# Conditioned expert layer with shared and routed parts, then a GRU

A Trainium2 kernel in raw Bass, and a series of changes to it. Each change is traced through the code, then its result is given.

The kernel runs in phases, each a Block of engine streams: `tokens` transposes x and forms router logits, `turned_weights` and `experts` run once for the shared and once for the routed experts, `input_shares` computes the GRU's input products, and `gru`, `all_settled` and `step_by_step` produce and check the recurrence. In `experts` SP loads each of eight tiles into `x_cols` and `base`, PE multiplies operands split into high and low parts, ACT applies the nonlinearity, and DVE adds the result into `base`, which SP stores back to DRAM. On-chip memory is reused between phases: `raw` holds weight units first and the routed call's `plain` later, and the routed `hi` and `lo` take the bytes of the shared weights and `plain`. Semaphores order the engines and DMAs within a phase; DMAs still in flight at its end are covered by count waits such as those on `x_loaded`, `shared_stored` and `x1_stored`.

## The inputs

The reference program's inputs, by name, type and shape:

~~~text
x: float32 [2, 2048, 512]
cond_1024: float32 [2, 512]
L0_cond_router_w: float32 [8, 512]
L0_cond_router_t_w: float32 [8, 512]
L0_cond_router_bias: float32 [8]
L0_cond_sw1: float32 [1024, 512]
L0_cond_sw3: float32 [1024, 512]
L0_cond_sw2: float32 [512, 1024]
L0_cond_rw1: float32 [8, 256, 512]
L0_cond_rw2: float32 [8, 512, 256]
L1_cond_W_z: float32 [512, 512]
L1_cond_U_z: float32 [512, 512]
L1_cond_C_z: float32 [512, 512]
L1_cond_b_z: float32 [512]
L1_cond_W_r: float32 [512, 512]
L1_cond_U_r: float32 [512, 512]
L1_cond_C_r: float32 [512, 512]
L1_cond_b_r: float32 [512]
L1_cond_W: float32 [512, 512]
L1_cond_U: float32 [512, 512]
L1_cond_C: float32 [512, 512]
L1_cond_b: float32 [512]
~~~

## The kernel

This version passes the check below. Parts that the changes do not touch are left out, as marked.

~~~python
from contextlib import ExitStack
import concourse.bass as bass
from concourse import mybir
ALU = mybir.AluOpType
ACT = mybir.ActivationFunctionType
AX = mybir.AxisListType
F32 = mybir.dt.float32
F32R = mybir.dt.float32r
F16 = mybir.dt.float16
BF16 = mybir.dt.bfloat16
I32 = mybir.dt.int32
P = 128
D = 512
KD = D // P
B = 2
T = 2048
TILE = 512
TILES = B * T // TILE
TT = TILE // P
BLOCKS = B * T // P
E = 8
HS = 1024
HR = 256
TOP_K = 2
EPS = 1e-9
SCALE = 1.0 / 3.0
PARTS = 3
NONE = -3.0e38
CH = 128
CHUNKS = T // CH
PER_TILE = TILE // CH
TURNS = 7
COARSE = 3
FINE = 3
LATE = TURNS - 1 - FINE
LOW = 2048.0
R, Z, C = range(3)
ROW = CH + 2
CHECKS = 2 * LATE + 1
BOUNDS = [KD * CH * x * x for x in [1e-3] * (2 * LATE) + [1e-6]]
class Shared:
    pass
def constants(nc, ctx, g):
    sb = lambda n, s, d: ctx.enter_context(nc.sbuf_tensor(n, s, d))
# ... lines 45 to 50 left out
    g.made = ctx.enter_context(nc.semaphore("constants_made"))
    with nc.Block() as block:
        @block.gpsimd
        def _(pool):
            nc.gpsimd.memset(g.ident[:], 0.0).then_inc(g.made, 1)
            nc.gpsimd.memset(g.ident_b[:], 0.0).then_inc(g.made, 1)
            nc.gpsimd.memset(g.select[:], 0.0).then_inc(g.made, 1)
            nc.gpsimd.memset(g.ones[:], 1.0).then_inc(g.made, 1)
            pool.wait_ge(g.made, 4)
            for t in (g.ident, g.ident_b):
                nc.gpsimd.affine_select(out=t[:], in_=t[:], compare_op=ALU.not_equal, fill=1.0, base=0,
                                        pattern=[[-1, P]], channel_multiplier=1).then_inc(g.made, 1)
            for q in range(PARTS):
                nc.gpsimd.affine_select(out=g.select[:], in_=g.select[:], compare_op=ALU.not_equal, fill=1.0,
                                        base=-q * E, pattern=[[-1, E], [0, P]], channel_multiplier=1
                                        ).then_inc(g.made, 1)
                pool.wait_ge(g.made, 7 + q)
def tokens(nc, g, x, cond, router_w, router_t_w, router_bias, conds, biases, ahead):
    with ExitStack() as ctx:
        sb = lambda n, s, d=F32: ctx.enter_context(nc.sbuf_tensor(n, s, d))
        ps = lambda n, s, d=F32: ctx.enter_context(nc.psum_tensor(n, s, d))
        sem = lambda n: ctx.enter_context(nc.semaphore(n))
# ... lines 73 to 101 left out
        with nc.Block() as block:
            @block.sync
            def _(sp):
                sp.dma_start(small[0:E, 0, :], router_w).then_inc(small_loaded, 16)
                sp.dma_start(small[0:E, 1, :], router_t_w).then_inc(small_loaded, 16)
                sp.dma_start(small[0:B, 2, :], cond).then_inc(small_loaded, 16)
                sp.dma_start(bias[:, 0, :], router_bias.partition_broadcast(P)).then_inc(small_loaded, 16)
                for q in range(2):
                    sp.dma_start(x_rows[q][:], x_v[q]).then_inc(x_loaded[q], 16)
                    sp.sem_inc(x_stored[q], 16)
                for c in range(3):
                    sp.dma_start(c_raw[:, c], conds[c].rearrange("(k p) n -> p k n", p=P)).then_inc(c_loaded, 16)
                    sp.dma_start(c_bias[0:1, c, :], biases[c].rearrange("(a n) -> a n", a=1)).then_inc(c_loaded, 16)
                with sp.Fori(0, half_tiles) as pair:
                    for q in range(2):
                        sp.wait_ge(cols_v, 2 * (2 * pair + q) + 4)
                        sp.wait_ge(cols_a, 2 * (2 * pair + q) + 4)
                        sp.dma_start(x_rows[q][:], x_v[(2 * pair + (2 + q)) % TILES]).then_inc(x_loaded[q], 16)
                        sp.dma_start(g.x_t[2 * pair + q], x_cols[q][:]).then_inc(x_stored[q], 16)
                ahead(sp)
                for q in range(2):
                    sp.wait_ge(x_stored[q], 16 * (half_tiles + 1))
                    sp.wait_ge(x_loaded[q], 16 * (half_tiles + 1))
            @block.tensor
            def _(pe):
# ... lines 127 to 138 left out
                with pe.Fori(0, half_tiles) as pair:
                    for q in range(2):
                        tile = 2 * pair + q
                        pe.wait_ge(x_loaded[q], 16 * (pair + 1))
                        for a in range(TT):
                            if a == 0:
# ... lines 145 to 157 left out
                        last.then_inc(logits_done, 1)
                pe.wait_ge(logits_kept, TILES + 2)
                for i in range(BLOCKS):
                    last = nc.tensor.transpose(turned[0][:, :, :].rearrange("p k q -> p (k q)")[:, i * E:(i + 1) * E],
# ... lines 162 to 187 left out
            def _(act):
                act.sem_inc(cols_a, 2)
                nc.scalar.activation(score[:, 0, 0:1], g.ones[:, 0:1], ACT.Sigmoid)
                with act.Fori(0, half_tiles) as pair:
                    for q in range(2):
                        act.wait_ge(x_stored[q], 16 * (pair + 1))
                        for a in (2, 3):
                            act.wait_ge(x_turned, TT * (2 * pair + q) + a + 1)
                            nc.scalar.activation(x_cols[q][:, :, a * P:(a + 1) * P], turned[a][:], ACT.Copy
                                                 ).then_inc(cols_a, 1)
                act.wait_ge(logits_turned, 1)
                nc.scalar.activation(score[:].rearrange("p i e -> p (i e)"),
                                     turned[0][:, :, :].rearrange("p k q -> p (k q)")[:, 0:BLOCKS * E], ACT.Sigmoid
                                     ).then_inc(scored, 1)
                for c in range(3):
                    act.wait_ge(rows_done, c + 1)
                    nc.scalar.activation(rows[:, c, :], turned[1 + c][0:B, :, :].rearrange("b k q -> b (k q)"),
                                         ACT.Copy).then_inc(rows_kept, 1)
                act.wait_ge(rows_done, 4)
                nc.scalar.activation(g.gate_bias[:].rearrange("p c m b -> p (c m b)"), turned[1][:, 0, 0:3 * KD * B],
                                     ACT.Copy)
            @block.vector
            def _(dve):
# ... lines 211 to 219 left out
                for b in range(B):
                    with dve.Fori(b * half_tiles // B, (b + 1) * half_tiles // B) as pair:
                        for q in range(2):
# ... lines 223 to 228 left out
                            nc.vector.tensor_scalar(logits[:, bass.ds((2 * pair + q) * TILE, TILE)], logits_p[q][:],
                                                    t_bias[:, b:b + 1], None, ALU.add).then_inc(logits_kept, 1)
                count = [0]
                def in_turn(ins):
# ... lines 233 to 269 left out
GROUP = 8
RAW = 16
def load_units(eng, raw, views, first, loaded):
    for u, view in enumerate(views, first):
        eng.dma_start(raw[:, u % RAW], view).then_inc(loaded[u // GROUP], 16)
def first_tile(nc, ctx, plain, tag):
    first = Shared()
    first.x_cols = plain[:, 0:KD]
    first.x_hi, first.x_lo = [ctx.enter_context(nc.sbuf_tensor(n + tag, [P, KD, TILE], F32R)) for n in ("x_hi", "x_lo")]
    first.loaded, first.hi_done, first.split = [ctx.enter_context(nc.semaphore(n + tag)) for n in (
        "x_loaded", "x_hi_done", "x_split")]
    return first
def tile_high(nc, act, first, i):
    act.wait_ge(first.loaded, 16 * (i + 1))
    for k in range(KD):
        nc.scalar.activation(first.x_hi[:, k, :], first.x_cols[:, k, :], ACT.Copy).then_inc(first.hi_done, 1)
def tile_low(nc, dve, first, i):
    for k in range(KD):
        dve.wait_ge(first.hi_done, KD * i + k + 1)
        ins = nc.vector.tensor_tensor(first.x_lo[:, k, :], first.x_cols[:, k, :], first.x_hi[:, k, :].bitcast(F32),
                                      ALU.subtract)
    ins.then_inc(first.split, 1)
def turned_weights(nc, g, raw, views, loaded, hi, lo, first, base_stored, tag):
    with ExitStack() as ctx:
        sem = lambda n: ctx.enter_context(nc.semaphore(n + tag))
        banks = 8
        blocks = [ctx.enter_context(nc.psum_tensor(f"blocks{q}{tag}", [P, 4 * P], F32)) for q in range(banks)]
        turned, hi_done, lo_done = sem("raw_turned"), sem("hi_done"), sem("lo_done")
        units = range(len(views))
        with nc.Block() as block:
            @block.sync
            def _(sp):
                if base_stored is None:
                    sp.dma_start(first.x_cols, g.x_t[0]).then_inc(first.loaded, 16)
                for u in units[RAW:]:
                    sp.wait_ge(turned, u - RAW + 1)
                    load_units(sp, raw, [views[u]], u, loaded)
                if base_stored is not None:
                    sp.wait_ge(turned, RAW + KD)
                    sp.dma_start(first.x_cols, g.x_t[0]).then_inc(first.loaded, 16)
                    sp.wait_ge(base_stored, 16 * (TILES + 1))
            @block.tensor
            def _(pe):
                for u in units:
                    if u % GROUP == 0:
                        pe.wait_ge(loaded[u // GROUP], 16 * GROUP)
                    if u >= banks:
                        pe.wait_ge(lo_done, u - banks + 1)
                    for k in range(4):
                        last = nc.tensor.transpose(blocks[u % banks][:, k * P:(k + 1) * P], raw[:, u % RAW, k, :],
                                                   g.ident[:])
                    last.then_inc(turned, 1)
            @block.scalar
            def _(act):
                for u in units:
                    if u == banks and base_stored is not None:
                        act.wait_ge(base_stored, 16 * (TILES + 1))
                    act.wait_ge(turned, u + 1)
                    nc.scalar.activation(hi[:, u, :], blocks[u % banks][:], ACT.Copy).then_inc(hi_done, 1)
                tile_high(nc, act, first, 0)
            @block.vector
            def _(dve):
                for u in units:
                    dve.wait_ge(hi_done, u + 1)
                    nc.vector.tensor_tensor(lo[:, u, :], blocks[u % banks][:], hi[:, u, :].bitcast(F32),
                                            ALU.subtract).then_inc(lo_done, 1)
                tile_low(nc, dve, first, 0)
PLAIN = 2 * KD + 4
def experts(nc, g, hi, lo, plain, first, blocks, gated, base_stored, ahead, tag):
    with ExitStack() as ctx:
        sb = lambda n, s, d=F32: ctx.enter_context(nc.sbuf_tensor(n + tag, s, d))
        ps = lambda n, s, d=F32: ctx.enter_context(nc.psum_tensor(n + tag, s, d))
        sem = lambda n: ctx.enter_context(nc.semaphore(n + tag))
        x_cols, base, x_hi, x_lo = first.x_cols, plain[:, KD:2 * KD], first.x_hi, first.x_lo
        bent, hidden = [[plain[:, 2 * KD + 2 * t + q] for q in range(2)] for t in range(2)]
        table_in = sb("table_in", [P, 1])
        hid_hi = [sb(f"hid_hi{q}", [P, TILE], F32R) for q in range(2)]
# ... lines 347 to 349 left out
        out = [ps(f"out{m}", [P, TILE]) for m in range(KD)]
        x_loaded, x_split = first.loaded, first.split
        up_done, factor_done = sem("up_done"), sem("factor_done")
        bent_done = sem("bent_done")
        hid_step, hid_split = sem("hid_step"), sem("hid_split")
        hid_used = sem("hid_used")
        out_done = sem("out_done")
        out_kept = sem("out_kept")
        base_loaded = sem("base_loaded")
        per = 1 if gated else HR // P
        down0 = 2 * blocks if gated else blocks
        with nc.Block() as block:
            @block.sync
            def _(sp):
                sp.sem_inc(base_stored, 16)
                ahead(sp)
                with sp.Fori(0, TILES) as i:
                    sp.wait_ge(base_stored, 16 * (i + 1))
                    sp.dma_start(base, (g.x_t if gated else g.shared)[i]).then_inc(base_loaded, 16)
                    sp.wait_ge(x_split, i + 1)
                    sp.dma_start(x_cols, g.x_t[(i + 1) % TILES]).then_inc(x_loaded, 16)
                    sp.wait_ge(out_kept, KD * (i + 2))
                    sp.dma_start((g.shared if gated else g.x1_t)[i], base).then_inc(base_stored, 16)
                sp.wait_ge(x_loaded, 16 * (TILES + 1))
            @block.tensor
            def _(pe):
                pe.sem_inc(hid_used, 2)
                def product(to, slots, columns, first=True, last=True):
                    for k, (slot, col) in enumerate(slots):
                        a_hi, a_lo = hi[:, slot, col:col + P], lo[:, slot, col:col + P]
                        b_hi, b_lo = columns(k)
                        nc.tensor.matmul(to, a_hi, b_hi, start=first and k == 0, stop=False)
                        nc.tensor.matmul(to, a_hi, b_lo, start=False, stop=False)
                        ins = nc.tensor.matmul(to, a_lo, b_hi, start=False, stop=last and k == len(slots) - 1)
                    return ins
                x_at = lambda k: (x_hi[:, k, :], x_lo[:, k, :])
                def down(i, j):
                    pe.wait_ge(hid_split, blocks * i + j + 1)
                    if j == 0:
                        pe.wait_ge(out_kept, KD * (i + 1))
                    for m in range(KD):
                        ins = product(out[m][:], [(down0 + j, m * P)],
                                      lambda k: (hid_hi[j % 2][:], hid_lo[j % 2][:]), j == 0, j == blocks - 1)
                        if j == blocks - 1 and m < KD - 1:
                            ins.then_inc(out_done, 1)
                    ins.then_inc(hid_used, 1)
                with pe.Fori(0, TILES) as i:
                    pe.wait_ge(x_split, i + 1)
                    for j in range(blocks):
                        product(up[j % 2][:], [(j, k * P) for k in range(KD)], x_at).then_inc(up_done, 1)
                        if gated:
                            product(factor[j % 2][:], [(blocks + j, k * P) for k in range(KD)], x_at
                                    ).then_inc(factor_done, 1)
                        elif j % per == 0:
                            e = j // per
                            nc.tensor.matmul(factor[e % 2][:], g.select[:, e, :],
                                             g.gates_t[:, bass.ds(i * TILE, TILE)], start=True, stop=True
                                             ).then_inc(factor_done, 1)
                        if j >= 1:
                            down(i, j - 1)
                    down(i, blocks - 1)
            @block.scalar
            def _(act):
                nc.scalar.activation(table_in[:], g.ones[:, 0:1], ACT.Silu if gated else ACT.Gelu)
                with act.Fori(0, TILES) as i:
                    for j in range(blocks):
                        act.wait_ge(up_done, blocks * i + j + 1)
                        nc.scalar.activation(bent[j % 2], up[j % 2][:], ACT.Silu if gated else ACT.Gelu
                                             ).then_inc(bent_done, 1)
                    act.wait_ge(factor_done if gated else up_done, blocks * (i + 1))
                    tile_high(nc, act, first, i + 1)
            @block.vector
            def _(dve):
                dve.sem_inc(out_kept, KD)
                with dve.Fori(0, TILES) as i:
                    for j in range(blocks):
                        n = blocks * i + j + 1
                        dve.wait_ge(bent_done, n)
                        if j % per == 0:
                            dve.wait_ge(factor_done, (blocks // per) * i + j // per + 1)
                        dve.wait_ge(hid_used, n)
                        nc.vector.tensor_tensor(hidden[j % 2], bent[j % 2], factor[j // per % 2][:], ALU.mult
                                                ).then_inc(hid_step, 1)
                        dve.wait_ge(hid_step, 2 * n - 1)
                        nc.vector.tensor_copy(hid_hi[j % 2][:], hidden[j % 2]).then_inc(hid_step, 1)
                        dve.wait_ge(hid_step, 2 * n)
                        nc.vector.tensor_tensor(hid_lo[j % 2][:], hidden[j % 2], hid_hi[j % 2][:].bitcast(F32),
                                                ALU.subtract).then_inc(hid_split, 1)
                    tile_low(nc, dve, first, i + 1)
                    dve.wait_ge(base_loaded, 16 * (i + 1))
                    for m in range(KD):
                        if m < KD - 1:
                            dve.wait_ge(out_done, (KD - 1) * i + m + 1)
                        else:
                            dve.wait_ge(hid_used, blocks * (i + 1) + 2)
                        nc.vector.scalar_tensor_tensor(base[:, m, :], out[m][:], SCALE, base[:, m, :],
                                                       ALU.mult, ALU.add).then_inc(out_kept, 1)
def input_shares(nc, g, weights, steps, x1_stored):
    with ExitStack() as ctx:
        sem = lambda n: ctx.enter_context(nc.semaphore("in_" + n))
        sb = lambda n, s, d=F32: ctx.enter_context(nc.sbuf_tensor("in_" + n, s, d))
        ps = lambda n, s: ctx.enter_context(nc.psum_tensor("in_" + n, s, F32))
        w_raw = [sb(f"w{c}", [P, KD, D]) for c in range(3)]
        u_raw = w_raw
        x1, table_in = sb("x1", [P, KD, TILE]), sb("table_in", [P, 1])
        x_hi, x_lo = [[sb(f"x_{n}{q}", [P, KD, TILE], F32R) for q in range(2)] for n in ("hi", "lo")]
        shares = sb("shares", [P, PER_TILE, 3, KD, CH])
        z0, cand0 = [sb(n, [P, PER_TILE, KD, CH], F16) for n in ("z0", "cand0")]
        guess = sb("guess", [P, PER_TILE, 2, KD, ROW], F16)
        banks = 6
        bank = [ps(f"bank{q}", [P, PER_TILE, CH]) for q in range(banks)]
        u_loaded = sem("u_loaded")
        w_loaded = [sem(f"w{c}_loaded") for c in range(3)]
        hi_done, rest_done = sem("hi_done"), sem("rest_done")
        x1_loaded, x_hi_done, x_split = sem("x1_loaded"), sem("x_hi_done"), sem("x_split")
        sum_done = sem("sum_done")
        kept_a, kept_v = sem("kept_a"), sem("kept_v")
        stored = sem("stored")
        gates_done = sem("gates_done")
        cleared, gain_done = sem("cleared"), sem("gain_done")
        guess_stored = sem("guess_stored")
        by_block = lambda w: w.rearrange("(k p) n -> p k n", p=P)
        blocks = [(c, m) for c in range(3) for m in range(KD)]
        each = len(blocks) // 2
        with nc.Block() as block:
            @block.sync
            def _(sp):
                for c in range(3):
                    sp.dma_start(w_raw[c][:], by_block(weights[c])).then_inc(w_loaded[c], 16)
                    if c == 0:
                        sp.wait_ge(x1_stored, 16 * TILES)
                        sp.dma_start(x1[:], g.x1_t[0]).then_inc(x1_loaded, 16)
                sp.sem_inc(stored, 3 * 16)
                sp.sem_inc(guess_stored, 16)
                sp.wait_ge(x1_stored, 16 * (TILES + 1))
                sp.wait_ge(rest_done, 3)
                for c in range(3):
                    sp.dma_start(u_raw[c][:], by_block(steps[c])).then_inc(u_loaded, 16)
                with sp.Fori(0, TILES) as i:
                    sp.wait_ge(x_split, i + 1)
                    sp.dma_start(x1[:], g.x1_t[(i + 1) % TILES]).then_inc(x1_loaded, 16)
                    for c in range(3):
                        sp.wait_ge(kept_a, each * i + 2 * c + 5)
                        sp.wait_ge(kept_v, each * i + 2 * c + 5)
                        sp.dma_start(g.shares[i].rearrange("q p c k t -> c p q k t")[c], shares[:, :, c]
                                     ).then_inc(stored, 16)
                    sp.wait_ge(gain_done, i + 1)
                    sp.dma_start(g.guess[i].rearrange("q p a k t -> p q (a k t)"), guess[:].rearrange("p q a k t -> p q (a k t)")
                                 ).then_inc(guess_stored, 16)
                sp.wait_ge(stored, 3 * 16 * (TILES + 1))
                sp.wait_ge(guess_stored, 16 * (TILES + 1))
                sp.wait_ge(x1_loaded, 16 * (TILES + 1))
            @block.tensor
            def _(pe):
                with pe.Fori(0, TILES // 2) as pair:
                    for q in range(2):
                        i = 2 * pair + q
                        pe.wait_ge(x_split, i + 1)
                        for n, (c, m) in enumerate(blocks):
                            if m == 0:
                                pe.wait_ge(rest_done, c + 1)
                            pe.wait_ge(kept_a if n % 2 == 0 else kept_v, each * i + n // 2 + 1)
                            to, cut = bank[n % banks][:], slice(m * P, (m + 1) * P)
                            for k in range(KD):
                                nc.tensor.matmul(to, g.w_hi[:, c, k, cut], x_hi[q][:, k, :], start=k == 0, stop=False)
                                nc.tensor.matmul(to, g.w_hi[:, c, k, cut], x_lo[q][:, k, :], start=False, stop=False)
                                last = nc.tensor.matmul(to, g.w_lo[:, c, k, cut], x_hi[q][:, k, :], start=False,
                                                        stop=k == KD - 1)
                            last.then_inc(sum_done, 1)
            @block.scalar
            def _(act):
# ... lines 521 to 523 left out
                def split_w(c):
                    act.wait_ge(w_loaded[c], 16)
                    nc.scalar.activation(g.w_hi[:, c, :, :], w_raw[c][:], ACT.Copy).then_inc(hi_done, 1)
# ... lines 527 to 533 left out
                for b in range(B):
                    with act.Fori(b * TILES // 4, (b + 1) * TILES // 4) as pair:
                        for q in range(2):
                            i = 2 * pair + q
                            for n, (c, m) in enumerate(blocks):
                                if n % 2:
                                    continue
                                act.wait_ge(sum_done, len(blocks) * i + n + 1)
                                act.wait_ge(stored, 3 * 16 * (i + 1))
                                if n in (KD, KD + 1):
                                    act.wait_ge(gates_done, 3 * (i + 1))
# ... lines 545 to 548 left out
                                if n == 2 * KD:
                                    act.wait_ge(kept_a, each * i + 7)
                                    act.wait_ge(kept_v, each * i + 7)
                                    act.wait_ge(guess_stored, 16 * (i + 1))
                                    nc.scalar.activation(z0[:], shares[:, :, Z], ACT.Sigmoid).then_inc(gates_done, 1)
                                    nc.scalar.activation(guess[:, :, 0, :, 1:CH + 1], shares[:, :, Z], ACT.Sigmoid,
# ... lines 555 to 566 left out
            def _(dve):
# ... lines 568 to 582 left out
                for b in range(B):
                    with dve.Fori(b * TILES // 4, (b + 1) * TILES // 4) as pair:
                        for q in range(2):
                            i = 2 * pair + q
                            for n, (c, m) in enumerate(blocks):
                                if n % 2 == 0:
                                    continue
                                dve.wait_ge(sum_done, len(blocks) * i + n + 1)
                                dve.wait_ge(stored, 3 * 16 * (i + 1))
                                if n in (KD, KD + 1):
                                    dve.wait_ge(gates_done, 3 * (i + 1))
                                nc.vector.tensor_scalar(shares[:, :, c, m, :], bank[n % banks][:],
                                                        g.gate_bias[:, c, m, b:b + 1], None, ALU.add
                                                        ).then_inc(kept_v, 1)
                                if n == 1:
# ... lines 598 to 600 left out
                                                    ).then_inc(gain_done, 1)
                    if b == 0:
                        for c in range(3):
                            dve.wait_ge(hi_done, c + 4)
                            nc.vector.tensor_tensor(u_raw[c][:], u_raw[c][:], g.u_hi[:, c, :, :], ALU.subtract
                                                    ).then_inc(rest_done, 1)
def gru(nc, g, out):
    with ExitStack() as ctx:
        sb = lambda n, s, d=F32: [ctx.enter_context(nc.sbuf_tensor(f"{n}_b{b}", s, d)) for b in range(B)]
        sem = lambda n: [ctx.enter_context(nc.semaphore(f"{n}_b{b}")) for b in range(B)]
        flat = [P, KD, CH]
        long = [P, KD, ROW]
        share_in, guess, x_add = sb("share_in", [P, 3, KD, CH]), sb("guess_in", [P, 2, KD, ROW], F16), sb("x_add", flat)
# ... lines 614 to 623 left out
        bank = [[ctx.enter_context(nc.psum_tensor(f"gate{c}_b{b}", flat, F32)) for c in range(3)] for b in range(B)]
        y_turned = [ctx.enter_context(nc.psum_tensor(f"y_turned_b{b}", [P, D], F32)) for b in range(B)]
# ... lines 626 to 639 left out
        table_in = ctx.enter_context(nc.sbuf_tensor("table_warmed", [P, 1], F32))
        banks_taken, cleared = [ctx.enter_context(nc.semaphore(n)) for n in ("banks_taken", "cleared")]
        shares, guesses = [t.rearrange("i q p c k t -> (i q) p c k t") for t in (g.shares, g.guess)]
        streams = range(B)
        before = lambda t: t[:, :, 0:CH]
        after = lambda t: t[:, :, 1:CH + 1]
        def all_turns(eng, turn):
            turn(0, 0, None)
            with eng.Fori(0, CHUNKS) as c:
                for k in range(1, TURNS):
                    turn(c, k, None)
                turn(c + 1, 0, c)
        with nc.Block() as block:
            @block.sync
            def _(sp):
                for b in streams:
                    sp.sem_inc(y_stored[b], 16)
                    sp.dma_start(share_in[b][:], shares[b * CHUNKS]).then_inc(share_loaded[b], 16)
                    sp.dma_start(guess[b][:], guesses[b * CHUNKS]).then_inc(guess_loaded[b], 16)
                with sp.Fori(0, CHUNKS // PER_TILE) as i, sp.Fori(0, PER_TILE) as q:
                    c = i * PER_TILE + q
                    after_c = (c + 1) % CHUNKS
                    for b in streams:
                        sp.wait_ge(seeded[b], 3 * (c + 1))
                        sp.dma_start(share_in[b][:], shares[b * CHUNKS + after_c]).then_inc(share_loaded[b], 16)
                        sp.wait_ge(h_step_done[b], TURNS * c + 1)
                        sp.dma_start(guess[b][:], guesses[b * CHUNKS + after_c]).then_inc(guess_loaded[b], 16)
                        sp.wait_ge(y_done[b], c + 1)
                        sp.dma_start(x_add[b][:], g.x1_t[b * (TILES // B) + i]
                                     [:, :, bass.ds(q * CH, CH)]).then_inc(x_add_loaded[b], 16)
                    for b in streams:
                        sp.wait_ge(y_kept[b], c + 2)
                        sp.dma_start(out[b, bass.ds(c * CH, CH), :], y_rows[b][:]).then_inc(y_stored[b], 16)
                for b in streams:
                    sp.wait_ge(y_stored[b], 16 * (CHUNKS + 1))
                    sp.wait_ge(share_loaded[b], 16 * (CHUNKS + 1))
                    sp.wait_ge(guess_loaded[b], 16 * (CHUNKS + 1))
            @block.tensor
            def _(pe):
# ... lines 679 to 684 left out
                ins.then_inc(banks_taken, 1)
                def add(to, weights, columns):
                    for m in range(KD):
                        for k in range(KD):
# ... lines 689 to 917 left out
def all_settled(nc, g):
    with ExitStack() as ctx:
        below = ctx.enter_context(nc.sbuf_tensor("below", [P, CHECKS, B, CHUNKS], F32))
        count = ctx.enter_context(nc.sbuf_tensor("count", [P, 1], F32))
        number = ctx.enter_context(nc.psum_tensor("number", [1, 1], F32))
        compared, counted, summed = [ctx.enter_context(nc.semaphore(n)) for n in ("compared", "counted", "summed")]
        with nc.Block() as block:
            @block.vector
            def _(dve):
                for kind in range(CHECKS):
                    nc.vector.tensor_scalar(below[:, kind], g.left[:, kind], BOUNDS[kind], None, ALU.is_le
                                            ).then_inc(compared, 1)
                dve.wait_ge(compared, CHECKS)
                nc.vector.tensor_reduce(count[:], below[:].rearrange("p a b c -> p (a b c)"), AX.X, ALU.add
                                        ).then_inc(counted, 1)
                dve.wait_ge(summed, 1)
                nc.vector.tensor_scalar(g.settled[:], number[:], float(P * CHECKS * B * CHUNKS), None, ALU.is_equal)
            @block.tensor
            def _(pe):
                pe.wait_ge(counted, 1)
                nc.tensor.matmul(number[:], count[:], g.ones[:, 0:1], start=True, stop=True).then_inc(summed, 1)
def step_by_step(nc, g, steps, out):
    with ExitStack() as ctx:
        sb = lambda n, s, d=F32: ctx.enter_context(nc.sbuf_tensor("st_" + n, s, d))
        ps = lambda n, s: ctx.enter_context(nc.psum_tensor("st_" + n, s, F32))
        sem = lambda n: ctx.enter_context(nc.semaphore("st_" + n))
# ... lines 944 to 958 left out
        state_kept, y_done, y_turn_done, y_kept, y_stored = [
            sem(n) for n in ("state_kept", "y_done", "y_turn_done", "y_kept", "y_stored")]
        def where_unsettled(eng, run):
            settled = eng.value_load(g.settled[0:1, 0:1], min_val=0, max_val=1)
            with eng.If(settled == 0):
# ... lines 964 to 966 left out
        with nc.Block() as block:
            @block.sync
            def _(sp):
                def run():
                    sp.sem_inc(y_stored, 16 * B)
                    for c in range(3):
                        sp.dma_start(u[c][:], steps[c].rearrange("(k p) n -> p k n", p=P)).then_inc(u_loaded, 16)
                    with sp.Fori(0, CHUNKS // PER_TILE) as i, sp.Fori(0, PER_TILE) as q:
                        c = i * PER_TILE + q
                        for b in range(B):
                            sp.dma_start(share[:, :, b], shares[b * CHUNKS + c]).then_inc(share_loaded, 16)
                            sp.dma_start(x_in[:, b], g.x1_t[b * (TILES // B) + i]
                                         [:, :, bass.ds(q * CH, CH)]).then_inc(x_loaded, 16)
                        for b in range(B):
                            sp.wait_ge(y_kept, B * c + b + 1)
                            sp.dma_start(out[b, bass.ds(c * CH, CH), :], y_rows[:, b]).then_inc(y_stored, 16)
                    sp.wait_ge(y_stored, 16 * B * (CHUNKS + 1))
                where_unsettled(sp, run)
            @block.tensor
            def _(pe):
                def add(to, weights, columns):
                    for m in range(KD):
                        for k in range(KD):
                            ins = nc.tensor.matmul(to[:, :, m], weights[:, k, m * P:(m + 1) * P], columns[:, :, k],
                                                   start=k == 0, stop=k == KD - 1)
                    return ins
                def run():
                    pe.wait_ge(u_loaded, 3 * 16)
                    with pe.Fori(0, CHUNKS) as c:
                        with pe.Fori(0, CH) as t:
                            n = c * CH + t + 1
                            pe.wait_ge(h_done, n)
                            for gate in (R, Z):
                                ins = add(of_h[:, gate], u[gate], h)
                            ins.then_inc(of_h_done, 1)
                            pe.wait_ge(rh_done, n)
                            add(of_rh, u[C], rh).then_inc(of_rh_done, 1)
                        pe.wait_ge(y_done, c + 1)
                        for b in range(B):
                            if b == 1:
                                pe.wait_ge(y_kept, B * c + 1)
                            for k in range(KD):
                                ins = nc.tensor.transpose(y_turned[:, k * P:(k + 1) * P], y[:, b, k, :], g.ident[:])
                            ins.then_inc(y_turn_done, 1)
                where_unsettled(pe, run)
            @block.scalar
            def _(act):
                def run():
                    with act.Fori(0, CHUNKS) as c:
                        with act.Fori(0, CH) as t:
                            n = c * CH + t + 1
                            act.wait_ge(rz_sum, n)
                            nc.scalar.activation(gates[:], sums[:, 0:2], ACT.Sigmoid).then_inc(rz_done, 1)
                            nc.scalar.activation(keep[:], sums[:, Z], ACT.Sigmoid, scale=-1.0).then_inc(keep_done, 1)
                            act.wait_ge(c_sum, n)
                            nc.scalar.activation(cand[:], sums[:, C], ACT.Tanh).then_inc(cand_done, 1)
                        for b in range(B):
                            act.wait_ge(y_turn_done, B * c + b + 1)
                            act.wait_ge(y_stored, 16 * B * (c + 1))
                            nc.scalar.activation(y_rows[:, b], y_turned[:], ACT.Copy).then_inc(y_kept, 1)
                where_unsettled(act, run)
            @block.gpsimd
            def _(pool):
                pool.nop()
            @block.vector
            def _(dve):
                def run():
                    nc.vector.memset(h[:], 0.0).then_inc(h_done, 1)
                    with dve.Fori(0, CHUNKS) as c:
# ... lines 1036 to 1060 left out
                        dve.wait_ge(state_kept, CH * (c + 1))
                        dve.wait_ge(x_loaded, 16 * B * (c + 1))
                        nc.vector.tensor_tensor(y[:], x_in[:], states[:], ALU.add).then_inc(y_done, 1)
                where_unsettled(dve, run)
def build(nc, x, cond, router_w, router_t_w, router_bias, sw1, sw3, sw2, rw1, rw2,
          w_z, u_z, c_z, b_z, w_r, u_r, c_r, b_r, w_c, u_c, c_c, b_c, out):
    g = Shared()
    dram = lambda n, s, d=F32: nc.dram_tensor(n, s, d, kind="Internal").ap()
    g.x_t, g.shared, g.x1_t = [dram(n, [TILES, P, KD, TILE]) for n in ("x_t", "shared_t", "x1_t")]
    g.shares = dram("input_shares", [TILES, PER_TILE, P, 3, KD, CH])
    g.guess = dram("first_guess", [TILES, PER_TILE, P, 2, KD, ROW], F16)
    rows4 = lambda w, j: w[j * P:(j + 1) * P, :].rearrange("p (k q) -> p k q", q=P)
    cols4 = lambda w, j: w[:, j * P:(j + 1) * P].rearrange("(k p) q -> p k q", p=P)
    n_s, n_r, per = HS // P, E * HR // P, HR // P
    up = rw1.rearrange("e h d -> (e h) d")
    down = rw2.rearrange("e (k p) (j q) -> e j p k q", p=P, q=P)
    shared_units = ([rows4(sw1, j) for j in range(n_s)] + [rows4(sw3, j) for j in range(n_s)]
                    + [cols4(sw2, j) for j in range(n_s)])
    routed_units = [rows4(up, j) for j in range(n_r)] + [down[j // per, j % per] for j in range(n_r)]
    with ExitStack() as ctx:
        sb = lambda n, s, d, to=ctx: to.enter_context(nc.sbuf_tensor(n, s, d))
        loaded_s, loaded_r = [[ctx.enter_context(nc.semaphore(f"units_{t}{i}")) for i in range(len(u) // GROUP)]
                              for t, u in (("s", shared_units), ("r", routed_units))]
        shared_stored, x1_stored = [ctx.enter_context(nc.semaphore(n)) for n in ("shared_stored", "x1_stored")]
        constants(nc, ctx, g)
        g.gate_bias = sb("gate_bias", [P, 3, KD, B], F32)
        with ExitStack() as raw_space:
            raw = sb("raw_units", [P, RAW, KD, P], F32, raw_space)
            tokens(nc, g, x, cond, router_w, router_t_w, router_bias, (c_r, c_z, c_c), (b_r, b_z, b_c),
                   lambda eng: load_units(eng, raw, shared_units[:RAW], 0, loaded_s))
            with ExitStack() as weights:
                hi, lo = [sb(f"shared_{s}", [P, len(shared_units), D], F32R, weights) for s in ("hi", "lo")]
                plain = sb("plain", [P, PLAIN, TILE], F32, weights)
                first = first_tile(nc, weights, plain, "_s")
                turned_weights(nc, g, raw, shared_units, loaded_s, hi, lo, first, None, "_s")
                experts(nc, g, hi, lo, plain, first, n_s, True, shared_stored,
                        lambda eng: load_units(eng, raw, routed_units[:RAW], 0, loaded_r), "_s")
            with ExitStack() as weights:
                hi, lo = [sb(f"routed_{s}", [P, len(routed_units), D], F32R, weights) for s in ("hi", "lo")]
                plain = raw[:].rearrange("p u k q -> p u (k q)")
                first = first_tile(nc, weights, plain, "_r")
                turned_weights(nc, g, raw, routed_units, loaded_r, hi, lo, first, shared_stored, "_r")
                experts(nc, g, hi, lo, plain, first, n_r, False, x1_stored, lambda eng: None, "_r")
        g.u_hi, g.u_lo = [sb(f"u_{s}", [P, 3, KD, D], F16) for s in ("hi", "lo")]
        g.left = sb("left", [P, CHECKS, B, CHUNKS], F32)
        g.settled = sb("settled", [1, 1], I32)
        with ExitStack() as weights:
            g.w_hi, g.w_lo = [sb(f"w_{s}", [P, 3, KD, D], F32R, weights) for s in ("hi", "lo")]
            input_shares(nc, g, (w_r, w_z, w_c), (u_r, u_z, u_c), x1_stored)
        gru(nc, g, out)
        all_settled(nc, g)
        step_by_step(nc, g, (u_r, u_z, u_c), out)
_INS = ['x', 'cond_1024', 'L0_cond_router_w', 'L0_cond_router_t_w', 'L0_cond_router_bias', 'L0_cond_sw1',
        'L0_cond_sw3', 'L0_cond_sw2', 'L0_cond_rw1', 'L0_cond_rw2', 'L1_cond_W_z', 'L1_cond_U_z', 'L1_cond_C_z',
        'L1_cond_b_z', 'L1_cond_W_r', 'L1_cond_U_r', 'L1_cond_C_r', 'L1_cond_b_r', 'L1_cond_W', 'L1_cond_U',
        'L1_cond_C', 'L1_cond_b']
_OUTS = [((2, 2048, 512), 'float32')]
def kernel(**inputs):
# ... lines 1119 to 1121 left out
    from concourse.bass_utils import run_bass_kernel_spmd as _run
    nc = _bacc.Bacc("TRN2", target_bir_lowering=False, num_devices=1)
    arrays, args = {}, []
    for name in _INS:
        a = _np.ascontiguousarray(inputs[name])
        arrays[f"in_{name}_dram"] = a
        args.append(nc.dram_tensor(f"in_{name}_dram", a.shape, _mybir.dt.from_np(a.dtype), kind="ExternalInput").ap())
    for i, (shape, dtype) in enumerate(_OUTS):
        dt = _mybir.dt.from_np(_np.dtype(dtype))
        args.append(nc.dram_tensor(f"out_{i}_dram", shape, dt, kind="ExternalOutput").ap())
# ... lines 1132 to 1135 left out
~~~

## The check

Each version is built for the chip and then run in the instruction-level simulator with its race detector on. The run must end, and the outputs must be finite and agree with the reference within bounds. A version can fail by a data race (a PSUM bank conflict among them), a semaphore race, a deadlock, NaN or inf, wrong values, a read of memory that it has not written, or a refusal by the build. The simulator fills memory that was never written with NaN and refuses most reads of bytes that still belong to an earlier tile.

## Change 1, to the kernel above

~~~diff
--- before.py
+++ after.py
@@ -322,8 +322,6 @@
             @block.scalar
             def _(act):
                 for u in units:
-                    if u == banks and base_stored is not None:
-                        act.wait_ge(base_stored, 16 * (TILES + 1))
                     act.wait_ge(turned, u + 1)
                     nc.scalar.activation(hi[:, u, :], blocks[u % banks][:], ACT.Copy).then_inc(hi_done, 1)
                 tile_high(nc, act, first, 0)
~~~

The change removes the wait on `base_stored` that the scalar engine makes at `u == banks` in `turned_weights`. Two things are to be checked: whether the last store out of the shared `base` has finished before the routed `hi` and `lo` are written over those bytes, and whether every store to `g.shared` is still confirmed before the routed `experts` loads it into `base`.

Per partition, one unit of `hi` or `lo` is 2 KiB. The shared `hi` and `lo` take 48 KiB each, so `base`, slots 4 to 7 of `plain`, lies 104 to 112 KiB in. The routed `hi` takes 64 KiB, so those bytes become `lo` units 20 to 23. DVE writes them after `hi_done`, which follows PE's transposes behind `pe.wait_ge(loaded[u // GROUP], 16 * GROUP)`: units 16 to 23, 128 counts.

SP issues those eight loads after its last store of `base`. All span 128 partitions, hence 16 engines. The Trainium skill, "DMA: Bandwidth & Descriptors", states that a semaphore increment lands only after every earlier write from its engine. With 128 counts the store has landed and its reads are over.

`shared_stored` receives 16 from `sp.sem_inc(base_stored, 16)` and 16 from each of eight stores, 144 in all. SP's stream in `turned_weights` keeps `sp.wait_ge(base_stored, 16 * (TILES + 1))`, also 144, and SP itself later issues the routed loads of `g.shared`. Every store is confirmed before them.

Verdict: it passes the check.

Result: the version passed the check.

## Change 2, to the kernel above

~~~diff
--- before.py
+++ after.py
@@ -481,7 +481,6 @@
                         sp.dma_start(x1[:], g.x1_t[0]).then_inc(x1_loaded, 16)
                 sp.sem_inc(stored, 3 * 16)
                 sp.sem_inc(guess_stored, 16)
-                sp.wait_ge(x1_stored, 16 * (TILES + 1))
                 sp.wait_ge(rest_done, 3)
                 for c in range(3):
                     sp.dma_start(u_raw[c][:], by_block(steps[c])).then_inc(u_loaded, 16)
~~~

The change removes the sync engine's wait for the full count of `x1_stored` in `input_shares`, keeping the earlier wait for `16 * TILES`. Two things are to be checked: whether the last store to `g.x1_t` has finished reading `base` before `g.u_hi` and `g.u_lo` are written there, and whether the load of `g.x1_t[TILES - 1]` into `x1` follows that store.

The routed `base` is 8 to 16 KiB into `raw`; `g.u_hi` and `g.u_lo`, 12 KiB each, later start where `raw` did. They are split from `u_raw`, which SP fills after `sp.wait_ge(rest_done, 3)`, when the three weights in the same buffers are split. Each weight's split begins with `act.wait_ge(w_loaded[c], 16)`. SP issues those loads after the last store to `g.x1_t`, and all span 128 partitions, hence 16 engines. By the Trainium skill, "DMA: Bandwidth & Descriptors", an increment lands only after every earlier write from its engine. So `w_loaded[0]` at 16 means that the store has landed and `base` has been read, before `u_raw` is even requested.

`sp.wait_ge(x1_stored, 16 * TILES)` asks for 128: the preset 16 and stores 0 to 6. That covers tile 0. `g.x1_t[7]` is loaded in trip 6, behind `sp.wait_ge(x_split, i + 1)`, which is 7. Seven split tiles mean that tile 0's load has arrived, and SP queued that load behind store 7. Its full count follows the store's write, so tile 7 is read as stored.

Verdict: it passes the check.

Result: the version passed the check.

## Change 3, to the kernel above

~~~diff
--- before.py
+++ after.py
@@ -361,15 +361,17 @@
         with nc.Block() as block:
             @block.sync
             def _(sp):
+                sp.dma_start(x_cols[:], g.x_t[0]).then_inc(x_loaded, 16)
                 sp.sem_inc(base_stored, 16)
                 ahead(sp)
                 with sp.Fori(0, TILES) as i:
                     sp.wait_ge(base_stored, 16 * (i + 1))
-                    sp.dma_start(base, (g.x_t if gated else g.shared)[i]).then_inc(base_loaded, 16)
+                    sp.dma_start(base[:], (g.x_t if gated else g.shared)[i]).then_inc(base_loaded, 16)
                     sp.wait_ge(x_split, i + 1)
-                    sp.dma_start(x_cols, g.x_t[(i + 1) % TILES]).then_inc(x_loaded, 16)
+                    sp.dma_start(x_cols[:], g.x_t[(i + 1) % TILES]).then_inc(x_loaded, 16)
                     sp.wait_ge(out_kept, KD * (i + 2))
-                    sp.dma_start((g.shared if gated else g.x1_t)[i], base).then_inc(base_stored, 16)
+                    sp.dma_start((g.shared if gated else g.x1_t)[i], base[:]).then_inc(base_stored, 16)
+                sp.wait_ge(base_stored, 16 * (TILES + 1))
                 sp.wait_ge(x_loaded, 16 * (TILES + 1))
             @block.tensor
             def _(pe):
~~~

The change adds a load of `g.x_t[0]` into `x_cols` at the start of `experts`, a final wait on `base_stored`, and `[:]` on DMA operands. Two things are to be checked: whether each `x_loaded` count awaited in `tile_high` means that the matching tile is in `x_cols`, and whether the final `x_loaded` wait covers every load into `x_cols`.

`turned_weights` already loads `g.x_t[0]` into `x_cols` and brings `x_loaded` to 16; `tile_low` for tile 0 then brings `x_split` to 1. In `experts` SP now starts a second load of `g.x_t[0]`, the one that brings `x_loaded` to 32. In trip 0 `sp.wait_ge(base_stored, 16 * (i + 1))` is met by SP's own increment, and `sp.wait_ge(x_split, i + 1)` by the count of 1 from before. SP then issues the load of `g.x_t[1]` into the same `x_cols`, with no wait for 32 between.

The Trainium skill, "DMA: Bandwidth & Descriptors", says that two DMAs on one queue start in order but the earlier need not have finished writing. The two writes of `x_cols` race. A second fault follows: `tile_high` for tile 1 awaits 32, which the extra load can supply without tile 1. The race comes first, because it lies between the two loads themselves.

At the end ten loads make 160 counts, while the final `x_loaded` wait asks for 144. The last load is still covered: the last `base` store is queued behind it, and the new `base_stored` wait awaits that store.

Verdict: it fails with a data race.

Result: the version failed with a data race.

~~~text
RaceCondition: Single-core race (core 0)
WRITE(plain) without proper synchronization with prior op WRITE(plain) that updates x_loaded_s to 32, but this WRITE only waited on x_loaded_s >= 16. Both are SDMA packets (numbered per (queue, engine) ring, over the whole run, in the order their producers registered them): prior is packets on HWDGE queue of SP (qSPDynamicHW) engines 0,1,2,3,4,5,6,7,8,9,10,11,12,13,14,15 (#53 on engine 0); current is packets on HWDGE queue of SP (qSPDynamicHW) engines 0,1,2,3,4,5,6,7,8,9,10,11,12,13,14,15 (#71 on engine 0): same ring (engine 0), but no packet from #53 up to (not including) #71 carries DMB or W [cut]
[cut]
~~~
